# Rotary causal attention, residual layer norms and a block-quantized linear layer

A Trainium2 kernel in raw Bass, and a series of changes to it. Each change is traced through the code, then its result is given.

The kernel steps through the batches, each step overlapping work of neighbouring batches: the first two and the last two are unrolled, and the rest run in a `Fori` loop that takes two batches per trip. The tensor engine projects, scores, multiplies and transposes into PSUM banks. The scalar engine computes exponentials and copies, the vector engine takes row maxima and layer-norm statistics, and gpsimd handles masks, sums and rounding. The query and key parts go out to `q_dram` and `k_dram` and come back stacked in `qs` and `ks`, by DMAs that `write_parts` and `stack` issue. All engines run their own programs, and only counted semaphores order them; the shared `misc_ps` banks are handed over with `misc_full` and `misc_free`.

## The inputs

The reference program's inputs, by name, type and shape:

~~~text
L0_attn_x: float32 [8, 512, 128]
L0_attn_wq: float32 [128, 128]
L0_attn_bq: float32 [128]
L0_attn_wk: float32 [128, 128]
L0_attn_bk: float32 [128]
L0_attn_wv: float32 [128, 128]
L0_attn_bv: float32 [128]
L0_attn_wp: float32 [128, 128]
L0_attn_bp: float32 [128]
L0_ffn_weight: float32 [128, 128]
L0_ffn_bias: float32 [128]
~~~

## The kernel

This version passes the check below. Parts that the changes do not touch are left out, as marked.

~~~python
from contextlib import ExitStack
import numpy as np
import concourse.bass as bass
from concourse import mybir
F32 = mybir.dt.float32
F32R = mybir.dt.float32r
BF16 = mybir.dt.bfloat16
U32 = mybir.dt.uint32
ALU = mybir.AluOpType
ACT = mybir.ActivationFunctionType
X = mybir.AxisListType.X
P = 128
BLOCK = 32
FP6_MAX = 7.5
SCALE_FLOOR = 1e-30
LN_EPS = 1e-5
N_HEAD = 16
MAGIC = 1.5 * 2.0 ** 20
MAGIC_ODD = MAGIC + 0.125
EXPONENT_BITS = 0x7F800000
NEG = -3.0e38
def build_layer(nc, x, xT_in, proj_wT, ffn_w, bias_cols, bias_rows, tables, out):
    B, T, C = x.shape
    H, D = N_HEAD, C // N_HEAD
    NT = T // P
    NP = H // 2
    NG = H // 4
    SLOTS = 10
    NB = C // BLOCK
    VW = 32
    assert C == P and D == 8 and NT == 4 and NG == 4 and B % 2 == 0
    q_dram = nc.dram_tensor("q_parts", (3, D, 2 * NP, T), F32).ap()
    k_dram = nc.dram_tensor("k_parts", (2, D, 2 * NP, T), F32).ap()
    with ExitStack() as ctx:
        def sb(name, shape, dt=F32):
            return ctx.enter_context(nc.sbuf_tensor(name, shape, dt))
        def ps(name, shape):
            return ctx.enter_context(nc.psum_tensor(name, shape, F32))
        def sem(name):
            return ctx.enter_context(nc.semaphore(name))
# ... lines 41 to 47 left out
        WQ, WK, WV, WO = range(4)
# ... lines 49 to 63 left out
        maxrow = sb("maxrow", [16, 2, P], F32R)
        prob = [sb(f"prob{i}", [P, SLOTS, T]) for i in range(2)]
        y_raw = sb("y_raw", [P, 2, T])
        rden = sb("rden", [P, NT, 4])
# ... lines 68 to 88 left out
        misc_ps = [ps(f"misc{i}", [P, T]) for i in range(2)]
        first_in = sem("first_in")
        const_in = sem("const_in")
        ones_in = [sem(f"ones_in{i}") for i in range(2)]
        fw_in = sem("fw_in")
        x_loaded = sem("x_loaded")
        res_loaded = sem("res_loaded")
        parts_out = [sem("q_parts_out"), sem("k_parts_out")]
        q_stacked = sem("q_stacked")
        k_stacked = sem("k_stacked")
        maxrow_in = sem("maxrow_in")
        stored = sem("stored")
        cleared_stacks = sem("cleared_stacks")
        ones_set = sem("ones_set")
        constants_set = sem("constants_set")
        masks_cast = sem("masks_cast")
# ... lines 105 to 110 left out
        hi_done = sem("hi_done")
        lo_done = sem("lo_done")
        max_full = sem("max_full")
        max_done = sem("max_done")
        exp_full = sem("exp_full")
        exp_done = sem("exp_done")
        masked = sem("masked")
        val_full = sem("val_full")
        y_copied = sem("y_copied")
        rden_set = sem("rden_set")
        xb_done = sem("xb_done")
        st1_done = sem("st1_done")
        mv1_done = sem("mv1_done")
        vpe1_done = sem("vpe1_done")
        rstd1_done = sem("rstd1_done")
        nmr1_done = sem("nmr1_done")
        x1_done = sem("x1_done")
        amax_done = sem("amax_done")
        mxs_done = sem("mxs_done")
        mxi_done = sem("mxi_done")
        xq_done = sem("xq_done")
        expo_done = sem("expo_done")
        mag_done = sem("mag_done")
        add_done = sem("add_done")
        even_done = sem("even_done")
        rnd_done = sem("rnd_done")
        min_done = sem("min_done")
        xd_done = sem("xd_done")
        x1b_done = sem("x1b_done")
        st2_done = sem("st2_done")
        mv2_done = sem("mv2_done")
        vpe2_done = sem("vpe2_done")
        rstd2_done = sem("rstd2_done")
        nmr2_done = sem("nmr2_done")
        x2_done = sem("x2_done")
        block = ctx.enter_context(nc.Block())
        x_tiles = x.rearrange("b (i p) c -> b p i c", p=P)
        out_tiles = out.rearrange("b (i p) c -> b p i c", p=P)
        EXP_SCALE = float(np.float32(1.0 / np.sqrt(D)))
        N_FIRST, N_CONST = 4, 3
        PARTS_OUT = (16 * 3, 16 * 2)
        Q_STACKED, K_STACKED = 16 * 6, 16 * 4
        MISC = [((0, 1), "linear"), ((0, 3), "max"), ((0, 5), "q"), ((0, 7), "v"), ((0, 9), "y"),
                ((1, 1), "y_back"), ((1, 3), "max"), ((1, 5), "project"), ((1, 7), "k"), ((1, 9), "y"),
                ((2, 3), "max"), ((2, 9), "y"),
                ((3, 3), "max"), ((3, 8), "xd"), ((3, 9), "y")]
        ACT_AT = {"q_swap": (0, 5), "k_swap": (1, 7), "y_back": (1, 1), "q_hi": (1, 4), "k_hi": (2, 5),
                  "xd": (3, 8), "norm1": [(2, 0), (2, 1), (2, 2), (2, 3)],
                  "norm2": [(0, 8), (0, 9), (1, 0), (1, 2)]}
        DVE_AT = {"stats2": (0, 3), "moments2": (0, 4), "q_cos": (0, 6), "q_sin": (0, 7),
                  "shift2": (0, 8), "stats1": (1, 6), "moments1": (1, 7), "k_cos": (1, 8),
                  "k_sin": (2, 1), "shift1": (2, 0), "block_scales": (2, 4), "binades": (2, 6),
                  "magic": (2, 8), "lower": (3, 3)}
        POOL_AT = {"deviation2": (0, 6), "q_sum": (1, 0), "bias1": (1, 2), "q_lo": (1, 6),
                   "deviation1": (1, 8), "k_sum": (2, 2), "over_scales": (2, 4), "k_lo": (2, 6),
                   "add_even": (2, 8), "add_odd": (2, 9), "sub_even": (3, 0), "sub_odd": (3, 2),
                   "dequantize": (3, 4), "bias2": (3, 6)}
        FRONT = ["q", "k"]
        BACK = ["y_back", "project", "xd", "linear"]
        FIRST_LOOPED, END_LOOPED = 2, B - 3
        def is_at(b, *ns):
            return isinstance(b, int) and b in ns
        def has_front(b):
            return not is_at(b, B - 2, B - 1)
        def misc_order(b):
            first, last = is_at(b, 0), is_at(b, B - 1)
            order = []
            for (g, k), what in MISC:
                if what in FRONT and not has_front(b) or last and (what == "v" or what == "max" and g == NG - 1):
                    continue
                if what == "linear" and is_at(b, 1):
                    continue
                if first and (what in BACK or what == "y" and g == 0):
                    if what == "y_back":
                        order.append(((g, k), "weights"))
                    continue
                order.append(((g, k), what))
            return order
        def place(what, g=None):
            return [at for at, w in MISC if w == what and g in (None, at[0])][0]
        class Use:
            def __init__(self, at, before):
                self.bank, self.ps = at % 2, misc_ps[at % 2]
                self.before = at // 2 + before[at % 2]
                self.full, self.free = misc_full[self.bank], misc_free[self.bank]
            def filled(self, eng):
                eng.wait_ge(self.full, self.before + 1)
            def emptied(self, eng):
                eng.wait_ge(self.free, self.before + 1)
            def take(self, eng):
                if not (isinstance(self.before, int) and self.before == 0):
                    eng.wait_ge(self.free, self.before)
        BEFORE = {what: Use(i, (0, 0)) for i, what in enumerate(["q0", "k0", "v", "q1", "k1", "max"])}
        def uses_before(b):
            counts = [len(BEFORE)] + [len(misc_order(a)) for a in range(b)]
            return [sum((n + 1 - bank) // 2 for n in counts) for bank in range(2)]
        def misc_use(b, what, g=None):
            at = [place_at for place_at, _ in misc_order(b)].index(place(what, g))
            if isinstance(b, int):
                return Use(at, uses_before(b))
            looped = uses_before(FIRST_LOOPED)
            return Use(at, [looped[bank] + (b - FIRST_LOOPED) * ((len(MISC) + 1 - bank) // 2) for bank in range(2)])
        TAIL = {what: Use(i, uses_before(B))
                for i, what in enumerate(["linear_before", "y", "y_back", "project", "xd", "linear"])}
        def max_bank(g, u):
            m = SLOTS * (g % 2) + u
            before = [j for j in range(m - 2 * SLOTS, m) if (j % (2 * SLOTS)) % 3 == m % 3][-1]
            return max_ps[m % 3], m - before
        def head(g, c):
            return 2 * g + c // 2, c % 2
        def at_hand(eng, count):
            if isinstance(count, int):
                return count
            reg = count_regs[0]
            eng.reg_mov(reg, count)
            return eng.snap(reg)
        count_regs = [None]
        def load_x(sp, f, par, use):
            use.filled(sp)
            sp.dma_start(xT[par][:, :], xT_in[f]).then_inc(x_loaded, 16)
        def send_max_rows(sp, b, g, use, par):
            use.emptied(sp)
            for s in range(2):
                sp.dma_start(qs[par][64 * s + 32:64 * s + 33, 2 * g:2 * g + 2, :].bitcast(F32),
                             maxrow[8 * s:8 * s + 8, g % 2, :].bitcast(F32)).then_inc(maxrow_in, 16)
        def load_residual(sp, b):
            if not (is_at(b, 0)):
                sp.wait_ge(mv1_done, b)
            sp.dma_start(x_res[:, :, :], x_tiles[b]).then_inc(res_loaded, 16)
        def write_parts(sp, f, which):
            dram = (q_dram, k_dram)[which]
            ready = at_hand(sp, 2 * f + 1 + which)
            if not is_at(f, 0):
                sp.wait_ge((q_stacked, k_stacked)[which], (Q_STACKED, K_STACKED)[which] * f)
            sp.wait_ge(lo_done, ready)
            for part, src in enumerate((part_hi[:, which, :].bitcast(F32), rot_b[:, which, :],
                                        part_hi[:, which, :].bitcast(F32))[:3 - which]):
                sp.dma_start(dram[part].rearrange("d h t -> (d h) t"), src).then_inc(parts_out[which], 16)
        def stack(sp, f, par, which):
            dram = (q_dram, k_dram)[which]
            arrived = at_hand(sp, PARTS_OUT[which] * (f + 1))
            if is_at(f, 0, 1):
                sp.wait_ge(cleared_stacks, 3 * (f + 1))
            elif which == 0:
                sp.wait_ge(exp_full, NG * SLOTS * (f - 1))
            sp.wait_ge(parts_out[which], arrived)
            for s in range(2):
                for r in range(2):
                    rows = slice(64 * s + 16 * r, 64 * s + 16 * r + 16)
                    part = r if which == 0 else 0
                    src = dram[part:part + 2, :, NP * s:NP * s + NP, :].rearrange("r d p t -> (r d) p t")
                    if which == 0:
                        sp.dma_start(qs[par][rows, :, :].bitcast(F32), src).then_inc(q_stacked, 16)
                    else:
                        sp.dma_start(ks[par][rows, :, s, :].bitcast(F32), src).then_inc(k_stacked, 16)
                if which == 0:
                    m = 64 * s + 32
                    sp.dma_start(qs[par][m:m + 1, :, :].bitcast(F32),
                                 ks[par][m + 8:m + 9, :, s, :].bitcast(F32)).then_inc(q_stacked, 16)
        def stack_ones(sp, par):
            sp.wait_ge(ones_set, 1)
            sp.wait_ge(cleared_stacks, 3 * (par + 1))
            for s in range(2):
                m = 64 * s + 32
                sp.dma_start(ks[par][m:m + 1, :, s, :].bitcast(F32), prob[0][0:NP, 0, :]).then_inc(ones_in[par], 16)
        def store(sp, b):
            sp.wait_ge(x2_done, b + 1)
            sp.dma_start(out_tiles[b], x2[:, :, :]).then_inc(stored, 16)
        @block.sync
        def _(sp):
            count_regs[0] = sp.alloc_register("count_at_hand")
            sp.dma_start(xT[0][:, :], xT_in[0]).then_inc(first_in, 16)
            sp.dma_start(wT[:, :, :], proj_wT).then_inc(first_in, 16)
            sp.dma_start(tab[:, 0:2 * T], tables[:, 0:2 * T]).then_inc(const_in, 16)
            sp.dma_start(xT[1][:, :], xT_in[1]).then_inc(x_loaded, 16)
            write_parts(sp, 0, 0)
            stack(sp, 0, 0, 0)
            stack_ones(sp, 0)
            write_parts(sp, 1, 0)
            write_parts(sp, 1, 1)
            stack_ones(sp, 1)
            send_max_rows(sp, 0, 0, BEFORE["max"], 0)
            def body(b, par):
                if has_front(b):
                    load_x(sp, b + 2, par, BEFORE["v"] if is_at(b, 0) else misc_use(b - 1, "v"))
                if not is_at(b, B - 1):
                    stack(sp, b + 1, 1 - par, 0)
                send_max_rows(sp, b, 1, misc_use(b, "max", 0), par)
                if not is_at(b, 0):
                    load_residual(sp, b - 1)
                if not is_at(b, B - 1):
                    stack(sp, b + 1, 1 - par, 1)
                send_max_rows(sp, b, 2, misc_use(b, "max", 1), par)
                if has_front(b):
                    write_parts(sp, b + 2, 0)
                if not is_at(b, 0, 1):
                    store(sp, b - 2)
                send_max_rows(sp, b, 3, misc_use(b, "max", 2), par)
                if has_front(b):
                    write_parts(sp, b + 2, 1)
                if not is_at(b, B - 1):
                    send_max_rows(sp, b + 1, 0, misc_use(b, "max", 3), 1 - par)
            body(0, 0)
            body(1, 1)
            with sp.Fori(FIRST_LOOPED, END_LOOPED, 2) as i:
                body(i, 0)
                body(i + 1, 1)
            body(B - 2, 0)
            body(B - 1, 1)
            load_residual(sp, B - 1)
            store(sp, B - 2)
            store(sp, B - 1)
            sp.wait_ge(stored, 16 * B + 1)
        def rotate_sum(eng, f, which):
            eng.wait_ge(sine_done, 2 * f + 1 + which)
            eng.tensor_tensor(rot_a[:, which, :], rot_a[:, which, :], rot_b[:, which, :], ALU.add)\
                .then_inc(rotated, 1)
        def split_lo(eng, f, which):
            eng.wait_ge(hi_done, 2 * f + 1 + which)
            eng.tensor_tensor(rot_b[:, which, :], rot_a[:, which, :], part_hi[:, which, :].bitcast(F32),
                              ALU.subtract).then_inc(lo_done, 1)
        @block.tensor
        def _(pe):
            def transposes(use, src):
                use.take(pe)
                for i in range(NT):
                    last = nc.tensor.transpose(use.ps[:, i * P:(i + 1) * P], src(i), ident)
                last.then_inc(use.full, 1)
            def project_front(f, use, w, par):
                if not is_at(f, 0):
                    pe.wait_ge(x_loaded, 16 * f)
                use.take(pe)
                nc.tensor.matmul(use.ps[:, :], wT[:, w, :], xT[par][:, :], start=True, stop=True)\
                    .then_inc(use.full, 1)
            def token_rows(use, source, weights):
                use.take(pe)
                for i in range(NT):
                    last = nc.tensor.matmul(use.ps[:, i * P:(i + 1) * P], source[:, i * P:(i + 1) * P],
                                            weights, start=True, stop=True)
                last.then_inc(use.full, 1)
            def score_unit(b, g, u, par):
                n = SLOTS * NG * b + SLOTS * g + u
                bank, ago = max_bank(g, u)
                if u == 0 and g == 0 and is_at(b, 1):
                    pe.wait_ge(ones_in[1], 16 * 2)
                if u == 0:
                    pe.wait_ge(q_stacked, Q_STACKED * (b + 1))
                    pe.wait_ge(k_stacked, K_STACKED * (b + 1))
                if not (isinstance(n, int) and n < ago):
                    pe.wait_ge(max_done, n - ago + 1)
                if u < 4:
                    parts = [(u, 3, 0)]
                    diagonal, mask = bank[:, 3 * P:T], causal_bf[:, 0, :]
                elif u < 8:
                    parts = [(u - 4, 2, 0), (u - 4, 0, 3 * P)]
                    diagonal, mask = bank[:, 2 * P:T].rearrange("p (w c) -> p w c", w=2), causal_bf[:, :, :]
                else:
                    parts = [(2 * (u - 8), 1, 0), (2 * (u - 8) + 1, 1, 2 * P)]
                    diagonal = bank[:, :].rearrange("p (w h c) -> p w h c", w=2, h=2)[:, :, 1, :]
# ... lines 370 to 378 left out
            def softmax_bank(b, g, k, par):
                n = NG * SLOTS * b + SLOTS * g + k
                if k == 0:
                    pe.wait_ge(maxrow_in, 32 * (NG * b + g + 1))
                if not (is_at(b, 0) and g == 0 and k < 2):
                    pe.wait_ge(exp_done, n - 1)
                if k < 4:
                    parts = [(k, 0, 0)]
                elif k < 8:
                    parts = [(k - 4, 3, 0), (k - 4, 1, P)]
                else:
                    parts = [(2 * (k - 8), 2, 0), (2 * (k - 8) + 1, 2, 2 * P)]
                for c, j, at in parts:
                    p, s = head(g, c)
                    last = nc.tensor.matmul(exp_ps[k % 2][:, at:at + T - j * P],
                                            ks[par][:, p, s, j * P:(j + 1) * P],
                                            qs[par][:, p, j * P:T], start=True, stop=True)
                last.then_inc(exp_full, 1)
            def value_part(b, g, j, par):
                n = NG * b + g
# ... lines 399 to 415 left out
            def turn_max(b, g, use):
                pe.wait_ge(max_done, SLOTS * (NG * b + g + 1))
                use.take(pe)
                nc.tensor.transpose(use.ps[0:16, 0:P], negmax[:, g % 2, :, :, :].rearrange("p s q i -> p (s q i)"),
                                    ident).then_inc(use.full, 1)
            def turn_y(b, g, use):
                pe.wait_ge(y_copied, NG * b + g + 1)
                transposes(use, lambda i: y_raw[:, g % 2, i * P:(i + 1) * P])
            def turn_y_back(use, last_y):
                last_y.emptied(pe)
                transposes(use, lambda i: y_tok[:, i, :, :].rearrange("p h d -> p (h d)"))
            def project_out(use, turned):
                turned.emptied(pe)
                token_rows(use, backT, wT[:, WO, :])
            def turn_xd(b, use):
                pe.wait_ge(xd_done, b + 1)
                transposes(use, lambda i: rnd[:, 1, NB * i:NB * (i + 1), :].rearrange("p n c -> p (n c)"))
            def linear(use, turned):
                turned.emptied(pe)
                token_rows(use, backT, fwT[:, :])
            def turn_weights(use):
                pe.wait_ge(fw_step, 12)
                use.take(pe)
                nc.tensor.transpose(use.ps[:, 0:P], fw_t[:, 3, :, :].rearrange("p n c -> p (n c)"),
                                    ident).then_inc(use.full, 1)
            pe.wait_ge(first_in, 16 * N_FIRST)
            project_front(0, BEFORE["q0"], WQ, 0)
            project_front(0, BEFORE["k0"], WK, 0)
# ... lines 444 to 504 left out
        def _(act):
            def copy_misc(use, dst, width=T):
                use.filled(act)
                nc.scalar.activation(dst, use.ps[:, 0:width], ACT.Copy).then_inc(use.free, 1)
            def swap(f, use, which):
                use.filled(act)
                if not is_at(f, 0):
                    act.wait_ge(parts_out[which], PARTS_OUT[which] * f)
                for to, at in ((0, 64), (64, 0)):
                    last = nc.scalar.activation(rot_b[to:to + 64, which, :], use.ps[at:at + 64, :], ACT.Copy)
                last.then_inc(swapped, 1)
            def split_hi(f, which):
                act.wait_ge(rotated, 2 * f + 1 + which)
                nc.scalar.activation(part_hi[:, which, :], rot_a[:, which, :], ACT.Copy).then_inc(hi_done, 1)
            def max_rows(b, g, use):
                n = NG * b + g
                use.filled(act)
                if not (is_at(b, 0) and g == 0):
                    act.wait_ge(maxrow_in, 32 * n)
                nc.scalar.activation(maxrow[:, g % 2, :], use.ps[0:16, 0:P], ACT.Copy).then_inc(use.free, 1)
            def exponentials(b, g, k):
                n = NG * SLOTS * b + SLOTS * g + k
                act.wait_ge(exp_full, n + 1)
                if k == 0 and not (is_at(b, 0) and g < 2):
                    act.wait_ge(val_full, NG * b + g - 1)
                nc.scalar.activation(prob[g % 2][:, k, :], exp_ps[k % 2][:, :], ACT.Exp,
                                     scale=EXP_SCALE).then_inc(exp_done, 1)
            def copy_y(b, g):
                n = NG * b + g
                act.wait_ge(val_full, n + 1)
                nc.scalar.activation(y_raw[:, g % 2, :], val_ps[:, :], ACT.Copy).then_inc(y_copied, 1)
            def norm(b, which, h, i, ready, done):
                if i == 0:
                    act.wait_ge(ready, b + 1)
                one = nc.scalar.activation(h[:, i, :], h[:, i, :], ACT.Identity,
                                           bias=nmr[:, which, i:i + 1], scale=rstd[:, which, i:i + 1])
                if i == NT - 1:
                    one.then_inc(done, 1)
            act.dma_start(tab[:, 2 * T:], tables[:, 2 * T:]).then_inc(first_in, 16)
            act.dma_start(bcol[:, :], bias_cols).then_inc(first_in, 16)
            act.dma_start(brow[:, :, :], bias_rows).then_inc(const_in, 16)
            act.dma_start(fw[:, :, :], ffn_w.rearrange("o (n c) -> o n c", c=BLOCK)).then_inc(const_in, 16)
# ... lines 547 to 557 left out
            def body(b, par):
                order = dict(misc_order(b))
                for g in range(NG):
                    for k in range(SLOTS):
                        exponentials(b, g, k)
                        if order.get((g, k)) == "max":
                            if g < NG - 1:
                                max_rows(b, g + 1, misc_use(b, "max", g))
                            else:
                                max_rows(b + 1, 0, misc_use(b, "max", g))
                        if k == 7 and not (is_at(b, 0) and g == 0):
                            copy_y(*((b, g - 1) if g > 0 else (b - 1, NG - 1)))
                        if has_front(b):
                            if (g, k) == ACT_AT["q_swap"]:
# ... lines 572 to 578 left out
                        if is_at(b, 0):
                            if (g, k) == ACT_AT["y_back"]:
                                copy_misc(misc_use(b, "y_back"), fwT[:, :], P)
                        else:
                            if (g, k) == ACT_AT["y_back"]:
                                copy_misc(misc_use(b, "y_back"), backT[:, :])
                            if (g, k) in ACT_AT["norm1"]:
                                norm(b - 1, 0, x1, ACT_AT["norm1"].index((g, k)), nmr1_done, x1_done)
                            if (g, k) == ACT_AT["xd"]:
                                copy_misc(misc_use(b, "xd"), backT[:, :])
                        if not is_at(b, 0, 1) and (g, k) in ACT_AT["norm2"]:
                            norm(b - 2, 1, x2, ACT_AT["norm2"].index((g, k)), nmr2_done, x2_done)
            body(0, 0)
# ... lines 592 to 607 left out
        def _(dve):
            V = nc.vector
            ready_reg = dve.alloc_register("stats_ready")
            def rotate_cos(f, use, which):
                dve.wait_ge(swapped, 2 * f + 1 + which)
                w = 2 * which
                V.scalar_tensor_tensor(rot_a[:, which, :], use.ps[:, :], bcol[:, w:w + 1], cos,
                                       ALU.add, ALU.mult).then_inc(use.free, 1)
            def rotate_sin(f, which):
                dve.wait_ge(swapped, 2 * f + 1 + which)
                w = 2 * which + 1
                V.scalar_tensor_tensor(rot_b[:, which, :], rot_b[:, which, :], bcol[:, w:w + 1], sin,
                                       ALU.add, ALU.mult).then_inc(sine_done, 1)
            def set_values(f, use, par):
                use.filled(dve)
                if isinstance(f, int) and f < 2:
                    dve.wait_ge(constants_set, 2)
                else:
                    dve.wait_ge(val_full, NG * (f - 1))
                bias = brow[:, 0, :].rearrange("p (a h d) -> p a h d", a=1, d=D).broadcast_to([P, NT, H, D])
                V.tensor_tensor(val[par][:, :, :, 0:D],
                                use.ps[:, :].rearrange("p (i h d) -> p i h d", i=NT, d=D), bias,
                                ALU.add).then_inc(use.free, 1)
            def row_maxima(b, g, u):
                dve.wait_ge(max_full, SLOTS * NG * b + SLOTS * g + u + 1)
                bank, _ = max_bank(g, u)
                nm = negmax[:, g % 2, :, :, :]
                def reduce(to, scores):
                    return V.tensor_reduce(to, scores, X, ALU.max, negate=True)
                if u < 4:
                    p, h = u // 2, u % 2
                    reduce(nm[:, h, p, 3:4], bank[:, :]).then_inc(max_done, 1)
                elif u < 8:
                    p, h = (u - 4) // 2, u % 2
                    reduce(nm[:, h, p, 2:3], bank[:, 0:3 * P])
                    reduce(nm[:, h, p, 0:1], bank[:, 3 * P:T]).then_inc(max_done, 1)
                else:
                    reduce(nm[:, :, u - 8, 1], bank[:, :].rearrange("p (h w) -> p h w", h=2))\
                        .then_inc(max_done, 1)
            def norm_y(b, g, use):
                use.filled(dve)
                src = use.ps[:, :].rearrange("p (i c w) -> p i c w", i=NT, w=VW)
                V.reciprocal(rden[:, :, :], src[:, :, :, D]).then_inc(rden_set, 1)
                dve.wait_ge(rden_set, NG * b + g + 1)
                r = rden[:, :, :].rearrange("p i (c a) -> p i c a", a=1).broadcast_to([P, NT, 4, D])
                V.tensor_tensor(y_tok[:, :, 4 * g:4 * g + 4, :], src[:, :, :, 0:D], r, ALU.mult)\
                    .then_inc(use.free, 1)
            def add_residual(b, use, h, other, other_ready):
                use.filled(dve)
                dve.wait_ge(other_ready, b + 1)
                if h is x2:
                    dve.wait_ge(stored, 16 * b + 1)
                V.tensor_tensor(h[:, :, :], use.ps[:, :].rearrange("p (i c) -> p i c", i=NT), other[:, :, :],
                                ALU.add).then_inc(use.free, 1)
            def row_stats(b, use, which, h, st_done):
                use.emptied(dve)
                for i in range(NT):
                    last = V.bn_stats(stats[:, which, i, :], h[:, i, :])
                last.then_inc(st_done, 1)
            def moments(b, which, st_done, mv_done):
                ready = b + 1
                if not isinstance(b, int):
                    dve.reg_mov(ready_reg, ready)
                    ready = dve.snap(ready_reg)
                dve.wait_ge(first_in, 16 * N_FIRST)
                dve.wait_ge(st_done, ready)
                for i in range(NT):
                    last = V.bn_aggr(mv[:, which, i, :], stats[:, which, i, :])
                last.then_inc(mv_done, 1)
            def shift(b, which, rstd_done, done):
                dve.wait_ge(rstd_done, b + 1)
                V.scalar_tensor_tensor(nmr[:, which, :], mv[:, which, :, 0], -1.0, rstd[:, which, :],
                                       ALU.mult, ALU.mult).then_inc(done, 1)
            def block_scales(b):
                dve.wait_ge(x1_done, b + 1)
                V.tensor_reduce(amax[:, :], x1[:, :, :].rearrange("p i (n c) -> p (i n) c", c=BLOCK), X,
                                ALU.max, apply_absolute_value=True).then_inc(amax_done, 1)
                dve.wait_ge(amax_done, b + 1)
                V.tensor_scalar(mxs[:, :], amax[:, :], 1.0 / FP6_MAX, SCALE_FLOOR, ALU.mult, ALU.max)\
                    .then_inc(mxs_done, 1)
                dve.wait_ge(mxs_done, b + 1)
                V.reciprocal(mxi[:, :], mxs[:, :]).then_inc(mxi_done, 1)
            def binades(b):
                dve.wait_ge(xq_done, b + 1)
                V.tensor_scalar(mag[:, 1, :, :].bitcast(U32), xq[:, :, :].bitcast(U32), EXPONENT_BITS, None,
                                ALU.bitwise_and).then_inc(expo_done, 1)
            def magic(b):
                dve.wait_ge(expo_done, b + 1)
                V.tensor_scalar(mag[:, 0, :, :], mag[:, 1, :, :], 1.0, MAGIC, ALU.max, ALU.mult)
                V.tensor_scalar(mag[:, 1, :, :], mag[:, 1, :, :], 1.0, MAGIC_ODD, ALU.max, ALU.mult)\
                    .then_inc(mag_done, 1)
            def lower(b):
                dve.wait_ge(rnd_done, b + 1)
                V.tensor_tensor(rnd[:, 0, :, :], rnd[:, 0, :, :], rnd[:, 1, :, :], ALU.min)\
                    .then_inc(min_done, 1)
            def quantize_weights():
                amx, scl, inv = fw_s[:, 0, :], fw_s[:, 1, :], fw_s[:, 2, :]
                a, m, r, o = (fw_t[:, i, :, :] for i in range(4))
                def spread(v):
                    return v.rearrange("p (n a) -> p n a", a=1).broadcast_to([P, NB, BLOCK])
                def step(n, ins):
                    ins.then_inc(fw_step, 1)
                    dve.wait_ge(fw_step, n)
# ... lines 711 to 713 left out
                step(4, V.tensor_tensor(a, fw[:, :, :], spread(inv), ALU.mult))
                step(5, V.tensor_scalar(m.bitcast(U32), a.bitcast(U32), EXPONENT_BITS, None, ALU.bitwise_and))
                step(6, V.tensor_scalar(m, m, 1.0, None, ALU.max))
                step(7, V.scalar_tensor_tensor(r, m, MAGIC, a, ALU.mult, ALU.add))
                step(8, V.scalar_tensor_tensor(r, m, -MAGIC, r, ALU.mult, ALU.add))
# ... lines 719 to 721 left out
                step(12, V.tensor_tensor(o, o, spread(scl), ALU.mult))
            V.memset(ks[0][:, :, 0, :].bitcast(F32), 0.0).then_inc(cleared_stacks, 1)
            dve.wait_ge(first_in, 16 * N_FIRST)
            dve.wait_ge(const_in, 16 * N_CONST)
            for which, use in enumerate((BEFORE["q0"], BEFORE["k0"])):
                rotate_cos(0, use, which)
# ... lines 728 to 735 left out
            quantize_weights()
            for u in range(SLOTS):
                row_maxima(0, 0, u)
            for u in range(SLOTS):
                row_maxima(0, 1, u)
            def body(b, par):
                first, last = is_at(b, 0), is_at(b, B - 1)
                order = dict(misc_order(b))
                for g in range(NG):
                    for k in range(SLOTS):
                        if g < 2:
                            row_maxima(b, g + 2, k)
                        elif not last:
                            row_maxima(b + 1, g - 2, k)
                        what = order.get((g, k))
                        if what == "y":
                            norm_y(*((b, g - 1) if g > 0 else (b - 1, NG - 1)), misc_use(b, "y", g))
                        if has_front(b):
                            for which, name in enumerate("qk"):
# ... lines 755 to 811 left out
        def _(gp):
            G = nc.gpsimd
            ready_reg = gp.alloc_register("mask_ready")
            def mask(b, g, m):
# ... lines 816 to 820 left out
                gp.wait_ge(masks_cast, 3)
                gp.wait_ge(exp_done, ready)
                pr = prob[g % 2]
                if m < 2:
# ... lines 825 to 832 left out
            def bias_residual(b):
                gp.wait_ge(res_loaded, 16 * (b + 1))
                if not (is_at(b, 0)):
                    gp.wait_ge(mv1_done, b)
                bias = brow[:, 1, :].rearrange("p (a c) -> p a c", a=1).broadcast_to([P, NT, P])
                G.tensor_tensor(x_res[:, :, :], x_res[:, :, :], bias, ALU.add).then_inc(xb_done, 1)
            def deviation(b, which, ready, mid, done):
                gp.wait_ge(ready, b + 1)
                G.tensor_tensor(vpe[:, which, :], mv[:, which, :, 1], eps4[:, :], ALU.add).then_inc(mid, 1)
                gp.wait_ge(mid, b + 1)
                G.tensor_tensor(rstd[:, which, :], vpe[:, which, :], half4[:, :], ALU.pow).then_inc(done, 1)
            def over_scales(b):
                gp.wait_ge(mxi_done, b + 1)
                inv = mxi[:, :].rearrange("p (n a) -> p n a", a=1).broadcast_to([P, NT * NB, BLOCK])
                G.tensor_tensor(xq[:, :, :], x1[:, :, :].rearrange("p i (n c) -> p (i n) c", c=BLOCK), inv,
                                ALU.mult).then_inc(xq_done, 1)
            def bias_x1(b):
                gp.wait_ge(x1_done, b + 1)
                if not (is_at(b, 0)):
                    gp.wait_ge(mv2_done, b)
                bias = brow[:, 2, :].rearrange("p (a c) -> p a c", a=1).broadcast_to([P, NT, P])
                G.tensor_tensor(x1_bias[:, :, :], x1[:, :, :], bias, ALU.add).then_inc(x1b_done, 1)
            def round_add(b, odd):
                gp.wait_ge(mag_done, b + 1)
                G.tensor_tensor(rnd[:, odd, :, :], xq[:, :, :], mag[:, odd, :, :], ALU.add).then_inc(add_done, 1)
            def round_sub(b, odd):
                gp.wait_ge(add_done, 2 * b + 1 + odd)
                G.tensor_tensor(rnd[:, odd, :, :], rnd[:, odd, :, :], mag[:, odd, :, :], ALU.subtract)\
                    .then_inc(rnd_done if odd else even_done, 1)
            def dequantize(b):
                gp.wait_ge(min_done, b + 1)
                s = mxs[:, :].rearrange("p (n a) -> p n a", a=1).broadcast_to([P, NT * NB, BLOCK])
                G.tensor_tensor(rnd[:, 1, :, :], rnd[:, 0, :, :], s, ALU.mult).then_inc(xd_done, 1)
            G.memset(qs[0][:, :, :].bitcast(F32), 0.0).then_inc(cleared_stacks, 1)
            G.memset(ks[0][:, :, 1, :].bitcast(F32), 0.0).then_inc(cleared_stacks, 1)
            G.memset(prob[0][0:NP, 0, :], 1.0).then_inc(ones_set, 1)
            G.memset(eps4[:, :], LN_EPS).then_inc(constants_set, 1)
            G.memset(half4[:, :], -0.5).then_inc(stored, 1)
            for v in val:
                last = G.memset(v[:, :, :, D:VW], 1.0)
            last.then_inc(constants_set, 1)
            gp.wait_ge(first_in, 16 * N_FIRST)
            G.tensor_copy(ident_bf[:, :], ident).then_inc(masks_cast, 1)
            for w in range(2):
# ... lines 877 to 881 left out
            for h in range(2):
                G.memset(ks[1][:, :, h, :].bitcast(F32), 0.0).then_inc(cleared_stacks, 1)
            G.memset(qs[1][:, :, :].bitcast(F32), 0.0).then_inc(cleared_stacks, 1)
            def body(b, par):
                for g in range(NG):
# ... lines 887 to 937 left out
def constants(T, C):
    D = C // N_HEAD
# ... lines 940 to 951 left out
def kernel(L0_attn_x, L0_attn_wq, L0_attn_bq, L0_attn_wk, L0_attn_bk, L0_attn_wv, L0_attn_bv, L0_attn_wp,
# ... lines 953 to 956 left out
    B, T, C = x.shape
    D = C // N_HEAD
# ... lines 959 to 972 left out
    aps = [nc.dram_tensor(n, a.shape, mybir.dt.from_np(a.dtype), kind="ExternalInput").ap()
           for n, a in arrays.items()]
    out = nc.dram_tensor("y", (B, T, C), F32, kind="ExternalOutput").ap()
# ... lines 976 to 979 left out
~~~

## The check

Each version is built for the chip and then run in the instruction-level simulator with its race detector on. The run must end, and the outputs must be finite and agree with the reference within bounds. A version can fail by a data race (a PSUM bank conflict among them), a semaphore race, a deadlock, NaN or inf, wrong values, a read of memory that it has not written, or a refusal by the build. The simulator fills memory that was never written with NaN and refuses most reads of bytes that still belong to an earlier tile.

## Change 1, to the kernel above

~~~diff
--- before.py
+++ after.py
@@ -147,7 +147,7 @@
         x_tiles = x.rearrange("b (i p) c -> b p i c", p=P)
         out_tiles = out.rearrange("b (i p) c -> b p i c", p=P)
         EXP_SCALE = float(np.float32(1.0 / np.sqrt(D)))
-        N_FIRST, N_CONST = 4, 3
+        N_FIRST, N_CONST = 3, 3
         PARTS_OUT = (16 * 3, 16 * 2)
         Q_STACKED, K_STACKED = 16 * 6, 16 * 4
         MISC = [((0, 1), "linear"), ((0, 3), "max"), ((0, 5), "q"), ((0, 7), "v"), ((0, 9), "y"),
~~~

The change lowers `N_FIRST` from 4 to 3, so every wait on `first_in` built from it asks for 48 instead of 64. Two things are to be checked: whether `ident` has landed before the gpsimd `tensor_copy` into `ident_bf` reads it, and whether `first_in` at 48 means that `xT[0]`, `wT`, the second part of `tab` and `bcol` are all complete before `project_front` and `rotate_cos` read them.

Four loads add 16 each to `first_in`: `xT[0]` and `wT` from the sync queue, `tab[:, 2 * T:]` and `bcol` from the scalar queue. `G.tensor_copy(ident_bf[:, :], ident)` stands behind `gp.wait_ge(first_in, 16 * N_FIRST)`, which now asks for 48 of the 64. That count ties the copy to 48 increments and names none of the four loads.

On the tensor engine `pe.wait_ge(first_in, 16 * N_FIRST)` is followed at once by `project_front(0, BEFORE["q0"], WQ, 0)`. There `is_at(f, 0)` skips the `x_loaded` wait, so `first_in` alone guards `wT` and `xT[0]`. The Trainium skill's DMA page says that DMAs from different issuing engines interleave on the same 16 DMA engines, with no order of completion between them.

The page does not order two DMAs through the same engine either, so 48 is reached by `xT[0]`, `wT` and `tab` while `bcol` is outstanding, and equally by `wT`, `tab` and `bcol` while `xT[0]` is outstanding. In the second order the matmul reads `xT[0]` before it lands. In the first, behind the same count, `bcol` can be unfilled. The tensor engine's wait does not fix which loads are complete.

Verdict: it fails with a semaphore race.

Result: the version failed with a semaphore race.

~~~text
SemaphoreRace: PE (I-419) waits for semaphore $100 first_in >= 48, which can be met by SP (I-52) (incremented it to 16), Activation (I-3344) (incremented it to 32), SP (I-53) (incremented it to 48) and also by Activation (I-3344) (incremented it to 32), SP (I-53) (incremented it to 48), Activation (I-3345) (incremented it to 64): on hardware the wait may pass after either.
~~~

## Change 2, to the kernel above

~~~diff
--- before.py
+++ after.py
@@ -147,7 +147,7 @@
         x_tiles = x.rearrange("b (i p) c -> b p i c", p=P)
         out_tiles = out.rearrange("b (i p) c -> b p i c", p=P)
         EXP_SCALE = float(np.float32(1.0 / np.sqrt(D)))
-        N_FIRST, N_CONST = 4, 3
+        N_FIRST, N_CONST = 3, 3
         PARTS_OUT = (16 * 3, 16 * 2)
         Q_STACKED, K_STACKED = 16 * 6, 16 * 4
         MISC = [((0, 1), "linear"), ((0, 3), "max"), ((0, 5), "q"), ((0, 7), "v"), ((0, 9), "y"),
@@ -218,15 +218,9 @@
             return max_ps[m % 3], m - before
         def head(g, c):
             return 2 * g + c // 2, c % 2
-        def at_hand(eng, count):
-            if isinstance(count, int):
-                return count
-            reg = count_regs[0]
-            eng.reg_mov(reg, count)
-            return eng.snap(reg)
-        count_regs = [None]
         def load_x(sp, f, par, use):
             use.filled(sp)
+            sp.wait_ge(ones_set, 1)
             sp.dma_start(xT[par][:, :], xT_in[f]).then_inc(x_loaded, 16)
         def send_max_rows(sp, b, g, use, par):
             use.emptied(sp)
@@ -239,21 +233,20 @@
             sp.dma_start(x_res[:, :, :], x_tiles[b]).then_inc(res_loaded, 16)
         def write_parts(sp, f, which):
             dram = (q_dram, k_dram)[which]
-            ready = at_hand(sp, 2 * f + 1 + which)
             if not is_at(f, 0):
                 sp.wait_ge((q_stacked, k_stacked)[which], (Q_STACKED, K_STACKED)[which] * f)
-            sp.wait_ge(lo_done, ready)
+            sp.wait_ge(lo_done, 2 * f + 1 + which)
             for part, src in enumerate((part_hi[:, which, :].bitcast(F32), rot_b[:, which, :],
                                         part_hi[:, which, :].bitcast(F32))[:3 - which]):
                 sp.dma_start(dram[part].rearrange("d h t -> (d h) t"), src).then_inc(parts_out[which], 16)
         def stack(sp, f, par, which):
             dram = (q_dram, k_dram)[which]
-            arrived = at_hand(sp, PARTS_OUT[which] * (f + 1))
-            if is_at(f, 0, 1):
-                sp.wait_ge(cleared_stacks, 3 * (f + 1))
-            elif which == 0:
-                sp.wait_ge(exp_full, NG * SLOTS * (f - 1))
-            sp.wait_ge(parts_out[which], arrived)
+            if which == 0:
+                if isinstance(f, int) and f < 2:
+                    sp.wait_ge(cleared_stacks, 3 * (f + 1))
+                else:
+                    sp.wait_ge(exp_full, NG * SLOTS * (f - 1))
+            sp.wait_ge(parts_out[which], PARTS_OUT[which] * (f + 1))
             for s in range(2):
                 for r in range(2):
                     rows = slice(64 * s + 16 * r, 64 * s + 16 * r + 16)
@@ -278,7 +271,6 @@
             sp.dma_start(out_tiles[b], x2[:, :, :]).then_inc(stored, 16)
         @block.sync
         def _(sp):
-            count_regs[0] = sp.alloc_register("count_at_hand")
             sp.dma_start(xT[0][:, :], xT_in[0]).then_inc(first_in, 16)
             sp.dma_start(wT[:, :, :], proj_wT).then_inc(first_in, 16)
             sp.dma_start(tab[:, 0:2 * T], tables[:, 0:2 * T]).then_inc(const_in, 16)
@@ -669,7 +661,7 @@
                 if not isinstance(b, int):
                     dve.reg_mov(ready_reg, ready)
                     ready = dve.snap(ready_reg)
-                dve.wait_ge(first_in, 16 * N_FIRST)
+                dve.wait_ge(first_in, 16)
                 dve.wait_ge(st_done, ready)
                 for i in range(NT):
                     last = V.bn_aggr(mv[:, which, i, :], stats[:, which, i, :])
~~~

The change lowers `N_FIRST` to 3, drops `at_hand`, limits the `cleared_stacks` wait in `stack` to q, as the `exp_full` wait already was, adds an `ones_set` wait to `load_x`, and lowers the `first_in` wait in `moments` to 16. Two things are to be checked: whether `first_in` at 48 covers every load its waiters read, and whether the memsets of `ks[0]` finish before `stack` writes k there.

`first_in` receives 64 in total: 16 each from the loads of `xT[0]` and `wT` on the sync queue and of `tab[:, 2 * T:]` and `bcol` on the scalar queue. With `N_FIRST` at 3, `pe.wait_ge(first_in, 16 * N_FIRST)` asks for 48. The DMA page of the Trainium skill gives DMAs no common completion order, whether they come from two issuing engines or from the same one, so any one of the four may be the missing load. If `tab`, `wT` and `bcol` land first, the tensor engine passes and `project_front(0, BEFORE["q0"], WQ, 0)` reads `xT[0]` early, since `is_at(f, 0)` skips `x_loaded`. The wait is ambiguous, a semaphore race.

`ks[0]` is cleared by one vector and one gpsimd memset, each counted in `cleared_stacks`. For k, `stack` now waits on `parts_out[1]` alone; at `f` = 0 that is 32, the two copies into `k_dram`, and it counts no memset. The direct guard is gone. But those copies carry the projection that `project_front(0, BEFORE["k0"], WK, 0)` makes, which itself stands behind the tensor engine's wait. The `first_in` fault is therefore met first.

Verdict: it fails with a semaphore race.

Result: the version failed with a semaphore race.

~~~text
SemaphoreRace: PE (I-398) waits for semaphore $100 first_in >= 48, which can be met by SP (I-52) (incremented it to 16), Activation (I-3323) (incremented it to 32), SP (I-53) (incremented it to 48) and also by Activation (I-3323) (incremented it to 32), SP (I-53) (incremented it to 48), Activation (I-3324) (incremented it to 64): on hardware the wait may pass after either.
~~~

## Change 3, to the kernel above

~~~diff
--- before.py
+++ after.py
@@ -669,7 +669,7 @@
                 if not isinstance(b, int):
                     dve.reg_mov(ready_reg, ready)
                     ready = dve.snap(ready_reg)
-                dve.wait_ge(first_in, 16 * N_FIRST)
+                dve.wait_ge(first_in, 16)
                 dve.wait_ge(st_done, ready)
                 for i in range(NT):
                     last = V.bn_aggr(mv[:, which, i, :], stats[:, which, i, :])
~~~

The change lowers the `first_in` wait in `moments` from `16 * N_FIRST` to 16, leaving the following wait on `st_done` as it was. Two things are to be checked: whether the vector engine's start-up wait on `first_in` already covers every load it reads, and whether `st_done` at `ready` alone orders the `bn_stats` writes to `stats` before `bn_aggr` reads them.

The vector engine's program begins with a memset and then `dve.wait_ge(first_in, 16 * N_FIRST)`, which is 64. Four loads add 16 each to `first_in`: `xT[0]`, `wT`, `tab[:, 2 * T:]` and `bcol`. At 64 nothing is outstanding, and this wait stands before the first `rotate_cos` and so before every `moments`. The later wait for 16 could be met by any one of the loads if it stood alone, but this queue has by then seen all four, so it passes at once and decides nothing. `moments` also reads none of the four buffers: it reads `stats` and writes `mv`.

`stats[:, which, i, :]` is written by four `V.bn_stats` on the same queue, and the increment of `st_done` rides on the fourth. The queue is strict FIFO, and the Vector page of the Trainium skill asks for a semaphore on a same-engine read after a write. `dve.wait_ge(st_done, ready)` is that semaphore. Each batch adds one to it and `ready` is `b + 1`, so batch 2 waits for 3. `st1_done` and `st2_done` are separate, as are the `which` slices. The order of `bn_aggr` after `bn_stats` never rested on `first_in`.

Verdict: it passes the check.

Result: the version passed the check.
